# Four-layer graph network with gated, relational and hyperbolic attention layers

A Trainium2 kernel in raw Bass, and a series of changes to it. Each change is traced through the code, then its result is given.

`sort_edges` groups the edge records by node tile, scatters them to DRAM by indirect DMA and loads them into `g.rec`, with one tile number in `g.pair_tile` for every two columns of 128 edges. `aggregate` then runs `LOOPS` = 52 turns of `RING` = 4 slots with `GRP` = 4 columns each: the scalar engine copies row indices and edge ends into ring buffers, and gpsimd gathers table rows by indirect DMA. The vector engine builds one-hot matrices in `hot`, the tensor engine multiplies them with `rows` into two PSUM banks per slot, and the vector engine adds both results into `acc` at the tile that `g.pair_tile` names. The semaphores `staged`, `landed[r]`, `hot_ready`, `summed`, `added` and `psum_free` order these engines. `neighbour_max` and `attend` walk the same columns with rings of their own, for the per-head extreme and for the weighted sums of the attention layer.

## The inputs

The reference program's inputs, by name, type and shape:

~~~text
x: float32 [3125, 256]
src: int32 [100000]
dst: int32 [100000]
edge_type_8: int32 [100000]
edge_weight: float32 [100000]
edge_weight_n2: float32 [100000]
L0_gnn_gamma: float32 [256]
L0_gnn_beta: float32 [256]
L0_gnn_W_in: float32 [256, 256]
L0_gnn_b_in: float32 [256]
L0_gnn_W_out: float32 [256, 256]
L0_gnn_b_out: float32 [256]
L0_gnn_W_x2i: float32 [512, 512]
L0_gnn_b_x2i: float32 [512]
L0_gnn_W_h2h: float32 [256, 512]
L1_gnn_basis: float32 [4, 256, 256]
L1_gnn_w_comp: float32 [8, 4]
L1_gnn_bias: float32 [256]
L2_gnn_W: float32 [256, 256]
L2_gnn_b_lin: float32 [256]
L2_gnn_att: float32 [4, 128]
L2_gnn_b_conv: float32 [256]
L3_gnn_weight: float32 [8, 256, 256]
L3_gnn_bias: float32 [256]
~~~

## The kernel

This version passes the check below. Parts that the changes do not touch are left out, as marked.

~~~python
from contextlib import ExitStack
import numpy as np
import concourse.bass as bass
from concourse import mybir
F32 = mybir.dt.float32
BF16 = mybir.dt.bfloat16
I32 = mybir.dt.int32
I16 = mybir.dt.int16
ALU = mybir.AluOpType
ACT = mybir.ActivationFunctionType
AX = mybir.AxisListType
P = 128
N = 3125
E = 100000
D = 256
R = 8
NB = 4
H = 4
DH = D // H
T = -(-N // P)
NP = T * P
LAST = N - (T - 1) * P
BUCKETS = T + 1
B32 = 32
GRP = 4
RING = 4
BODY = GRP * RING
EC = -(-E // (P * BODY)) * BODY
EH = EC // 2
PAIRS = -(-E // (2 * P)) + T
CH = -(-2 * PAIRS // BODY) * BODY
CHP = -(-(P * EC + BUCKETS * (2 * P - 1)) // (2 * P)) * 2 + GRP
LOOPS = CH // BODY
EPS = 1e-5
MAXN = 1.0 - 0.004
LARGEST = float(np.float32(1.0 - 1e-7))
STEP = 2.0 ** 100
class Count:
    def __init__(self, eng, sem):
        self.eng, self.sem, self.n, self.base, self.k = eng, sem, 0, None, 0
    def step(self, ins):
        ins.then_inc(self.sem, 1)
        if self.base is None:
            self.n += 1
        else:
            self.k += 1
    def value(self):
        return self.n if self.base is None else self.base + self.k
    def wait(self, but=0):
        self.eng.wait_ge(self.sem, self.value() - but)
    def enter(self, i, per):
# ... lines 52 to 56 left out
class Mem:
    def __init__(self, nc, ctx, tag):
        self.nc, self.ctx, self.tag, self.sems = nc, ctx, tag, []
        ctx.callback(self.clear)
# ... lines 61 to 64 left out
    def sb(self, name, shape, dt=F32):
        return self.ctx.enter_context(self.nc.sbuf_tensor(f"{self.tag}_{name}", shape, dt))
    def ps(self, name, shape, dt=F32):
        return self.ctx.enter_context(self.nc.psum_tensor(f"{self.tag}_{name}", shape, dt))
    def sem(self, name):
        self.sems.append(self.nc.alloc_semaphore(f"{self.tag}_{name}"))
        return self.sems[-1]
class Shared:
    pass
def make_constants(nc, g):
    with ExitStack() as ctx:
# ... lines 76 to 79 left out
        block = ctx.enter_context(nc.Block())
        @block.gpsimd
        def _(pool):
            nc.gpsimd.iota(nums[:], [[1, CHP]], base=0, channel_multiplier=0).then_inc(made, 1)
            nc.gpsimd.iota(pair_nums[:], [[2 * P, CHP // 2]], base=0, channel_multiplier=0).then_inc(made, 1)
            nc.gpsimd.memset(g.ident[:], 0.0).then_inc(made, 1)
            nc.gpsimd.memset(g.earlier[:], 1.0).then_inc(made, 1)
            nc.gpsimd.memset(g.ones_b[:], 1.0)
            nc.gpsimd.memset(g.ones_f[:], 1.0)
            pool.wait_ge(made, 4)
            nc.gpsimd.tensor_copy(g.iota[:], nums[:])
            nc.gpsimd.tensor_copy(g.pair_start[:], pair_nums[:])
            nc.gpsimd.tensor_copy(g.iota_b[:], nums[:, 0:P])
            nc.gpsimd.affine_select(out=g.ident[:], in_=g.ident[:], compare_op=ALU.not_equal, fill=1.0,
                                    base=0, pattern=[[-1, P]], channel_multiplier=1).then_inc(made, 1)
            pool.wait_ge(made, 5)
            nc.gpsimd.tensor_copy(g.ident_b[:], g.ident[:])
            nc.gpsimd.affine_select(out=g.earlier[:], in_=g.earlier[:], compare_op=ALU.is_gt, fill=0.0,
                                    base=0, pattern=[[1, P]], channel_multiplier=-1)
def sort_edges(nc, g, a, h_dram):
    src, dst, etype, w_in, w_out = (a[n] for n in ("src", "dst", "edge_type_8", "edge_weight", "edge_weight_n2"))
    rec_dram = [nc.dram_tensor(f"records_by_{k}", (P * CHP, 4), F32) for k in ("dst", "src")]
    with ExitStack() as ctx:
# ... lines 103 to 163 left out
        def _(sp):
# ... lines 165 to 179 left out
            for k in range(2):
                for r in range(RING):
                    sp.wait_ge(landed[r], 16 * GRP * steps * (k + 1))
                sp.dma_start(g.rec[k][:].rearrange("p c w -> p (c w)"),
                             rec_dram[k].ap().rearrange("(p c) w -> p (c w)", p=P)).then_inc(rec_in, 16)
# ... lines 185 to 187 left out
        def _(dve):
# ... lines 189 to 195 left out
            c.step(nc.vector.memset(empty, 0.0))
            c.wait()
            nc.vector.memset(empty[:, :, 2], -1.0).then_inc(filled, 1)
            nc.vector.memset(zeros[:], 0.0)
            dve.wait_ge(edges_in, 160)
            for k in range(2):
# ... lines 202 to 206 left out
                c.step(nc.vector.scalar_tensor_tensor(rank, other[:], float(R), e_type[:], ALU.mult, ALU.add))
                c.wait()
                c.step(nc.vector.tensor_copy(tile_b[:], tile_no))
                nc.vector.tensor_copy(rec[:, :, 2], local)
                c.step(nc.vector.tensor_scalar(rec[:, :, 1], rank, float(N * R - 1), None, ALU.min))
                c.wait()
                if k:
                    dve.wait_ge(ranked, BUCKETS * k)
                for b in range(BUCKETS):
                    nc.vector.tensor_scalar(hot_of[b], tile_b[:], float(b), None,
                                            ALU.is_equal).then_inc(hot_ready, 1)
                dve.wait_ge(totaled, k + 1)
                for h in range(2):
                    c.step(nc.vector.tensor_tensor_scan(
                        running[:, h * EH:(h + 1) * EH], total[0:B32, h, 0:EH], zeros[:],
                        0.0 if h == 0 else running[:, EH - 1:EH], ALU.add, ALU.max))
                    c.wait()
                c.step(nc.vector.tensor_scalar(sizes_i[:, 0:1], running[:, EC - 1:EC], float(2 * P - 1), None, ALU.add))
                c.wait()
                c.step(nc.vector.tensor_scalar(sizes_i[:, 1:2], sizes_i[:, 0:1], 8, 8, ALU.arith_shift_right,
                                               ALU.arith_shift_left))
                c.wait()
                c.step(nc.vector.tensor_copy(sizes[:, 0:1], sizes_i[:, 1:2]))
                c.wait()
                dve.sem_inc(sized, 1)
                dve.wait_ge(based, k + 1)
                c.step(nc.vector.tensor_copy(sizes[:, 1:2], ranks[0:B32, 0, 0, 0:1]))
                c.wait()
                c.step(nc.vector.tensor_tensor(sizes[:, 2:3], sizes[:, 0:1], sizes[:, 1:2], ALU.add))
                for h in range(2):
                    cols = slice(h * EH, (h + 1) * EH)
                    c.step(nc.vector.scalar_tensor_tensor(running[:, cols], running[:, cols], sizes[:, 1:2],
                                                          total[0:B32, h, 0:EH], ALU.add, ALU.subtract))
                c.wait()
                c.step(nc.vector.tensor_scalar(passed[:], g.pair_start[0:B32, :], sizes[:, 2:3], None, ALU.is_ge))
                c.step(nc.vector.tensor_copy(parts[0:B32, :], running))
                c.wait()
                c.step(nc.vector.tensor_tensor(rest_of, running, parts[0:B32, :], ALU.subtract))
                c.wait()
                c.step(nc.vector.tensor_copy(middle[:], rest_of))
                c.wait()
                nc.vector.tensor_copy(parts[B32:2 * B32, :], middle[:])
                c.step(nc.vector.tensor_tensor(rest_of, rest_of, middle[:], ALU.subtract))
                c.wait()
                nc.vector.tensor_copy(parts[2 * B32:3 * B32, :], rest_of).then_inc(split, 1)
                dve.wait_ge(tiled, k + 1)
                nc.vector.tensor_scalar(g.pair_tile[k][:], ranks[:, 1, 1, 0:CHP // 2], float(T), None,
                                        ALU.min).then_inc(picked, 1)
                if k == 0:
                    c.step(nc.vector.memset(pos, 0.0))
                    c.wait()
                for b in range(BUCKETS):
                    dve.wait_ge(ranked, BUCKETS * k + b + 1)
                    if b:
                        dve.wait_ge(picked, (BUCKETS + 1) * k + b + 1)
                    nc.vector.copy_predicated(pos.rearrange("p (h c) -> p h c", h=2),
                                              hot_of[b].bitcast(I16).rearrange("p (h c) -> p h c", h=2),
                                              ranks[:, b % 2, :, 0:EH]).then_inc(picked, 1)
                dve.wait_ge(picked, (BUCKETS + 1) * (k + 1))
                c.step(nc.vector.tensor_copy(pos_i, pos))
                c.wait()
                nc.vector.tensor_scalar(tile_no, pos_i, 7, None, ALU.arith_shift_right)
                c.step(nc.vector.tensor_scalar(local, pos_i, P - 1, None, ALU.bitwise_and))
                c.wait()
                c.step(nc.vector.scalar_tensor_tensor(place[k][:], local, float(CHP), tile_no, ALU.mult,
                                                      ALU.add))
                c.wait()
                dve.sem_inc(placed, 1)
            v = Vector(nc, dve, c, roots)
            dve.wait_ge(summed, 1)
            v.ts(mean[:], p_mean[:, 0, 0:D], 1.0 / N, ALU.mult)
            v.tt(g.h, g.x[:], over_tiles(mean[:]), ALU.subtract)
            dve.wait_ge(emptied, 32)
            nc.vector.tensor_tensor(g.tmp, g.h, g.h, ALU.mult).then_inc(squared, 1)
            dve.wait_ge(summed, 2)
            v.ts(var[:], p_mean[:, 1, 0:D], 1.0 / N, ALU.mult, EPS, ALU.add)
            v.sqrt(rstd[:], var[:], tmp[:])
# ... lines 284 to 289 left out
        def _(pe):
            pe.wait_ge(masks, 8)
            for k in range(2):
                for b in range(BUCKETS):
                    pe.wait_ge(hot_ready, BUCKETS * k + b + 1)
                    for h in range(2):
                        last = nc.tensor.matmul(total[0:B32, h, 0:EH], row_of[:, B32 - 1 - b:2 * B32 - 1 - b],
# ... lines 297 to 299 left out
                nc.tensor.matmul(ranks[0:B32, 0, 0, 0:1], below[:], sizes[:, 0:1],
                                 start=True, stop=True).then_inc(based, 1)
                pe.wait_ge(split, k + 1)
                nc.tensor.matmul(ranks[:, 1, 1, 0:CHP // 2], g.ones_b[0:B32, :], passed[:],
                                 start=True, stop=True).then_inc(tiled, 1)
                for b in range(BUCKETS):
                    pe.wait_ge(picked, (BUCKETS + 1) * k + b)
# ... lines 307 to 314 left out
            for t in range(T):
                last = nc.tensor.matmul(p_mean[:, 0, 0:D], g.ones_f[:], g.x[:, t, :], start=t == 0, stop=t == T - 1)
            last.then_inc(summed, 1)
            pe.wait_ge(masked, 2)
            pe.wait_ge(squared, 1)
            for t in range(T):
                last = nc.tensor.matmul(p_mean[:, 1, 0:D], ones_last[:] if t == T - 1 else g.ones_f[:],
                                        g.tmp[:, t, :], start=t == 0, stop=t == T - 1)
            last.then_inc(summed, 1)
        @block.scalar
        def _(act):
            def stage(k, at, r):
                s = slice(r * GRP, (r + 1) * GRP)
                nc.scalar.copy(ring_place[:, s], place[k][:, bass.ds(at, GRP)])
                nc.scalar.copy(ring_rec[:, s, :], records[k][:, bass.ds(at, GRP), :]).then_inc(staged, 1)
            for k in range(2):
                act.wait_ge(placed, k + 1)
                if k:
                    roots.root(act, rstd[:], var[:])
                for r in range(RING):
                    if k:
                        act.wait_ge(landed[r], 16 * GRP * steps)
                    stage(k, r * GRP, r)
                with act.Fori(1, steps) as i:
                    for r in range(RING):
                        act.wait_ge(landed[r], i * (16 * GRP) + 16 * GRP * steps * k)
                        stage(k, i * BODY + r * GRP, r)
        @block.gpsimd
        def _(pool):
            nc.gpsimd.memset(row_of[:], 0.0).then_inc(masks, 1)
            nc.gpsimd.memset(pick[:], 0.0).then_inc(masks, 1)
            nc.gpsimd.memset(below[:], 1.0).then_inc(masks, 1)
            pool.wait_ge(masks, 3)
            nc.gpsimd.memset(row_of[:, B32 - 1:B32], 1.0).then_inc(masks, 1)
            for n in range(3):
                pool.wait_ge(masks, 4 + n)
# ... lines 351 to 354 left out
            nc.gpsimd.affine_select(out=below[:], in_=below[:], compare_op=ALU.is_gt, fill=0.0,
                                    base=0, pattern=[[1, B32]], channel_multiplier=-1).then_inc(masks, 1)
            nc.gpsimd.memset(ones_last[:], 1.0).then_inc(masked, 1)
            pool.wait_ge(masked, 1)
            nc.gpsimd.affine_select(out=ones_last[:], in_=ones_last[:], compare_op=ALU.is_gt, fill=0.0,
                                    base=LAST, pattern=[[0, P]], channel_multiplier=-1).then_inc(masked, 1)
            pool.wait_ge(emptied, 32)
            for k in range(2):
                with pool.Fori(0, steps) as i:
                    for r in range(RING):
                        pool.wait_ge(staged, i * RING + (r + 1 + RING * steps * k))
                        pool.sem_inc(tick, 1)
                        for j in range(r * GRP, (r + 1) * GRP):
                            pool.indirect_dma_start(rec_dram[k].ap(), bass.IndirectOffsetOnAxis(
                                ap=ring_place[:, j:j + 1], axis=0), ring_rec[:, j, :], None).then_inc(landed[r], 16)
def aggregate(nc, g, tag, k, table, words, word, acc, weighted, ones_column):
    width = words + ones_column
    with ExitStack() as ctx:
        m = Mem(nc, ctx, tag)
        rows = m.sb("rows", [P, BODY, width])
        hot = m.sb("hot", [P, BODY, P])
        ring_row = m.sb("ring_row", [P, BODY], I32)
        ring_end = m.sb("ring_end", [P, BODY, 2])
        sums = m.ps("sums", [P, 2 * RING, 512])
        ready = m.sem("ready")
        staged = m.sem("staged")
        tick = m.sem("tick")
        hot_ready = m.sem("hot_ready")
        summed = m.sem("summed")
        psum_free = m.sem("psum_free")
        added = m.sem("added")
        landed = [m.sem(f"landed_{r}") for r in range(RING)]
        block = ctx.enter_context(nc.Block())
        @block.scalar
        def _(act):
            def stage(at, r):
                s = slice(r * GRP, (r + 1) * GRP)
                nc.scalar.copy(ring_row[:, s], g.rec[k][:, bass.ds(at, GRP), word])
                nc.scalar.copy(ring_end[:, s, :], g.rec[k][:, bass.ds(at, GRP), 2:4]).then_inc(staged, 1)
            for r in range(RING):
                stage(r * GRP, r)
            with act.Fori(1, LOOPS) as i:
                for r in range(RING):
                    act.wait_ge(summed, i * RING + (r + 1 - RING))
                    stage(i * BODY + r * GRP, r)
        @block.gpsimd
        def _(pool):
            if ones_column:
                nc.gpsimd.memset(rows[:, :, words:width], 1.0).then_inc(ready, 1)
            with pool.Fori(0, LOOPS) as i:
                for r in range(RING):
                    pool.wait_ge(staged, i * RING + (r + 1))
                    pool.sem_inc(tick, 1)
                    for j in range(r * GRP, (r + 1) * GRP):
                        pool.indirect_dma_start(rows[:, j, 0:words], None, table, bass.IndirectOffsetOnAxis(
                            ap=ring_row[:, j:j + 1], axis=0)).then_inc(landed[r], 16)
        @block.tensor
        def _(pe):
            if ones_column:
                pe.wait_ge(ready, 1)
            with pe.Fori(0, LOOPS) as i:
                for r in range(RING):
                    pe.wait_ge(landed[r], i * (16 * GRP) + 16 * GRP)
                    pe.wait_ge(hot_ready, i * RING + (r + 1))
                    pe.wait_ge(psum_free, i * RING + (r + 1))
                    for q in range(GRP):
                        j = r * GRP + q
                        last = nc.tensor.matmul(sums[:, 2 * r + q // 2, 0:width], hot[:, j, :], rows[:, j, :],
                                                start=q % 2 == 0, stop=q % 2 == 1)
                    last.then_inc(summed, 1)
        @block.vector
        def _(dve):
            def build(i, r):
                dve.wait_ge(staged, i * RING + (r + 1))
                s = slice(r % RING * GRP, (r % RING + 1) * GRP)
                if weighted:
                    for j in range(s.start, s.stop):
                        last = nc.vector.tensor_scalar(hot[:, j, :], g.iota[:, 0:P], ring_end[:, j, 0:1],
                                                       ring_end[:, j, 1:2], ALU.is_equal, ALU.mult)
                else:
                    last = nc.vector.tensor_tensor(
                        hot[:, s, :], g.iota[:, 0:P].unsqueeze(1).broadcast_to([P, GRP, P]),
                        ring_end[:, s, 0].unsqueeze(2).broadcast_to([P, GRP, P]), ALU.is_equal)
                last.then_inc(hot_ready, 1)
            def turn_of(i, last_turn):
                tiles = tiles_of(nc, mybir.EngineType.DVE, g.pair_tile[k], i * (BODY // 2), BODY // 2)
                for r in range(RING):
                    if not (last_turn and r >= RING - 2):
                        build(i, r + 2)
                    dve.wait_ge(summed, i * RING + (r + 1))
                    for q in range(2):
                        if not (isinstance(i, int) and i + r + q == 0):
                            dve.wait_ge(added, i * (2 * RING) + (2 * r + q))
                        at = acc[:, bass.ds(tiles[2 * r + q], 1), 0:width].rearrange("p t d -> p (t d)")
                        nc.vector.tensor_tensor(at, sums[:, 2 * r + q, 0:width], at, ALU.add).then_inc(added, 1)
                    dve.wait_ge(added, i * (2 * RING) + (2 * r + 2))
                    dve.sem_inc(psum_free, 1)
            dve.sem_inc(psum_free, RING)
            build(0, 0)
            build(0, 1)
            turn_of(0, False)
            with dve.Fori(1, LOOPS - 1) as i:
                turn_of(i, False)
            turn_of(LOOPS - 1, True)
class Vector:
    def __init__(self, nc, dve, count, roots=None):
        self.nc, self.dve, self.c, self.roots, self.asked = nc, dve, count, roots, 0
    def did(self, ins):
        self.c.step(ins)
        self.c.wait()
    def ts(self, out, x, s0, op0, s1=None, op1=ALU.bypass):
        self.did(self.nc.vector.tensor_scalar(out, x, s0, s1, op0, op1))
    def tt(self, out, x, y, op):
# ... lines 468 to 488 left out
    def __init__(self, nc, m):
        self.nc, self.asked, self.given, self.k = nc, m.sem("root_asked"), m.sem("root_given"), 0
# ... lines 491 to 494 left out
class NormTiles:
    def __init__(self, m):
        self.stats = m.sb("stats", [P, T, 6])
        self.mean, self.var, self.tmp, self.root = (m.sb(n, [P, T]) for n in ("ln_mean", "ln_var", "ln_tmp", "ln_root"))
def in_pairs(eng, count, body):
    with eng.Fori(0, count // 2) as u:
        body(u * 2, 0)
        body(u * 2 + 1, 1)
    if count % 2:
        body(count - 1, (count - 1) % 2)
def in_turns(eng, body):
    body(0)
    with eng.Fori(1, LOOPS - 1) as i:
        body(i)
    body(LOOPS - 1)
def tiles_of(nc, engine, pair_tile, first, count):
    return nc.values_load_multi_w_load_instructions(
        pair_tile[0:1, bass.ds(first, count)], engines=[engine], min_val=0, max_val=T,
        skip_runtime_bounds_check_because="sort_edges counts them up from 0 and cuts them off at T")[1]
# ... lines 514 to 519 left out
def normalise(nc, g, ln, dve, c, v):
# ... lines 521 to 525 left out
    c.leave(T)
    c.wait()
    v.tt(mean[:], stats[:, :, 1], stats[:, :, 4], ALU.add)
    v.tt(tmp[:], stats[:, :, 1], stats[:, :, 4], ALU.subtract)
# ... lines 530 to 563 left out
        def _(sp):
            sp.wait_ge(cleared, 1)
            for n, w in enumerate(("L0_gnn_W_in_T", "L0_gnn_W_out_T")):
                sp.dma_start(w_first[:, n, :, :], a[w].rearrange("(s p) i -> p s i", p=P)).then_inc(loaded, 16)
            sp.dma_start(w_x[:], a["L0_gnn_W_x2i"].rearrange("(s p) i -> p s i", p=P)).then_inc(loaded, 16)
            sp.dma_start(w_all[:, 4:6, :], a["L0_gnn_W_h2h"].rearrange("(s p) i -> p s i", p=P)).then_inc(loaded, 16)
            for n, b in enumerate(("L0_gnn_b_in", "L0_gnn_b_out")):
                for s in range(2):
                    sp.dma_start(b_cols[:, 2 * n + s, n:n + 1],
                                 a[b][s * P:(s + 1) * P].rearrange("(p a) -> p a", a=1)).then_inc(loaded, 16)
            sp.dma_start(b_x[:], a["L0_gnn_b_x2i"].rearrange("(a d) -> a d", a=1)).then_inc(loaded, 16)
# ... lines 575 to 600 left out
            def step(t, b):
                transposes(t + 1, 1 - b)
                products(t, b)
# ... lines 604 to 609 left out
            def stage(t, b):
                nc.scalar.copy(tile[:, b, 0, :], g.acc[:, bass.ds(t, 1), 0:D].rearrange("p t d -> p (t d)")).then_inc(staged, 1)
                nc.scalar.copy(tile[:, b, 1, :], g.acc2[:, bass.ds(t, 1), 0:D].rearrange("p t d -> p (t d)")).then_inc(staged, 1)
# ... lines 613 to 620 left out
            def step(t, b):
                back_of(t + 1, 1 - b)
                stage(t + 2, b)
                tanhs(t, b)
# ... lines 625 to 648 left out
            def stage(t, b):
                nc.vector.tensor_copy(side[:, b, :], sides[:, bass.ds(t, 1), :].rearrange("p t d -> p (t d)")).then_inc(staged, 1)
                nc.vector.tensor_copy(tile[:, b, 2, :], g.h[:, bass.ds(t, 1), :].rearrange("p t d -> p (t d)")).then_inc(staged, 1)
# ... lines 652 to 665 left out
            def step(t, b):
                back_of(t + 1, 1 - b)
                stage(t + 2, b)
                update(t, b)
# ... lines 670 to 720 left out
        def _(pool):
            if not relational:
                pool.wait_ge(loaded, loads)
                for s in range(2):
                    nc.gpsimd.tensor_copy(mix[:, s, :].rearrange("p (j b) -> p j b", b=NB),
                                          comp[:].unsqueeze(1).broadcast_to([P, P // NB, NB])).then_inc(made, 1)
                pool.wait_ge(made, 2)
                for s in range(2):
                    v = mix[:, s, :].rearrange("p (j b) -> p j b", b=NB)
                    nc.gpsimd.affine_select(out=v, in_=v, compare_op=ALU.is_ge, fill=0.0, base=P * s,
                                            pattern=[[-R, P // NB], [0, NB]], channel_multiplier=1).then_inc(made, 1)
                pool.wait_ge(made, 4)
                for s in range(2):
                    v = mix[:, s, :].rearrange("p (j b) -> p j b", b=NB)
                    nc.gpsimd.affine_select(out=v, in_=v, compare_op=ALU.is_ge, fill=0.0, base=R - 1 - P * s,
                                            pattern=[[R, P // NB], [0, NB]], channel_multiplier=-1).then_inc(made, 1)
# ... lines 737 to 761 left out
        def _(act):
            act.sem_inc(low_out, 1)
            def tile_work(t, q, refill):
                act.wait_ge(turn, t + 1)
                nc.scalar.copy(turned[:], p_t[:]).then_inc(back, 1)
                act.wait_ge(product, t * 2 + 1)
                if refill is not None:
                    act.wait_ge(stored[q], refill)
                nc.scalar.copy(table[:, q, 0:4, :], p_o[:, 0:2, :, :].rearrange("p a b d -> p (a b) d")
                               ).then_inc(low_out, 1)
            for q in range(2):
                tile_work(q, q, None)
            with act.Fori(1, T // 2) as i:
                for q in range(2):
                    tile_work(i * 2 + q, q, i * 16)
            tile_work(T - 1, 0, 16 * (T // 2))
# ... lines 778 to 809 left out
        def _(act):
            roots.root(act, ln.root[:], ln.var[:])
        @block.sync
        def _(sp):
            sp.dma_start(bias[:], row_of_all(bias_ap)).then_inc(loaded, 16)
            if out is not None:
                sp.wait_ge(ready, 1)
                sp.dma_start(out[0:(T - 1) * P, :].rearrange("(t p) d -> p t d", p=P), g.x[:, 0:T - 1, :]
                             ).then_inc(stored, 16)
                sp.dma_start(out[(T - 1) * P:N, :], g.x[0:LAST, T - 1, :]).then_inc(stored, 16)
                sp.wait_ge(stored, 32)
        @block.vector
        def _(dve):
            c = Count(dve, vec)
            v = Vector(nc, dve, c, roots)
            dve.wait_ge(loaded, 16)
            acc = g.acc[:, 0:T, 0:D]
            v.tt(acc, acc, over_tiles(bias[:]), ALU.add)
            v.ts(acc, acc, 0.0, ALU.max)
            v.tt(g.x[:], g.x[:], acc, ALU.add)
            normalise(nc, g, ln, dve, c, v)
            dve.sem_inc(ready, 1)
def hyperbolic_prepare(nc, g, a, lx_dram, msg_dram, sj_dram):
    with ExitStack() as ctx:
# ... lines 834 to 873 left out
        def _(pe):
            pe.wait_ge(loaded, 48)
            with pe.Fori(0, T) as t:
                pe.wait_ge(staged, t + 1)
                for q in range(2):
                    last = nc.tensor.transpose(p_t[:, q, :], tile[:, q * P:(q + 1) * P], g.ident[:])
                last.then_inc(turn, 1)
                pe.wait_ge(back, t + 1)
                pe.wait_ge(copied, t + 1)
                for q in range(2):
                    last = nc.tensor.matmul(p_w[:, 0:D], turned[:, q, :], w[:, q, :], start=q == 0, stop=q == 1)
                last.then_inc(product, 1)
        @block.scalar
        def _(act):
            act.sem_inc(copied, 1)
            with act.Fori(0, T) as t:
                act.wait_ge(turn, t + 1)
                nc.scalar.copy(turned[:], p_t[:, 0:2, :]).then_inc(back, 1)
                act.wait_ge(product, t + 1)
                nc.scalar.copy(y[:, bass.ds(t, 1), :].rearrange("p t d -> p (t d)"), p_w[:, 0:D]).then_inc(copied, 1)
            roots.root(act, b["nb"][:], b["bb"][:])
            roots.root(act, s["nx"][:], s["xx"][:])
# ... lines 896 to 906 left out
        def _(dve):
# ... lines 908 to 939 left out
            S = {n: t[:] for n, t in s.items()}
# ... lines 941 to 1001 left out
            dve.wait_ge(lx_in, 128)
            y4 = y.rearrange("p t (h d) -> p t h d", h=H)
            tmp4 = tmp.rearrange("p t (h d) -> p t h d", h=H)
            for lo, out in ((0, g.si), (DH, g.sj)):
                for h in range(H):
                    v.tt(tmp4[:, :, h, :], y4[:, :, h, :], over_tiles(att[:, h, lo:lo + DH]), ALU.mult)
                v.row_sum(out[:].rearrange("p t h -> p (t h)"), tmp.rearrange("p t (h d) -> p (t h) d", h=H))
            dve.sem_inc(scored, 1)
def neighbour_max(nc, g, sj_dram):
    PER = GRP * 2
    with ExitStack() as ctx:
        m = Mem(nc, ctx, "nmax")
        rows = m.sb("rows", [P, BODY, H])
        ring_row = m.sb("ring_row", [P, BODY], I32)
        away = m.sb("away", [P, BODY, P])
        short = m.sb("short", [P, 2, H, P])
        minus_local = m.sb("minus_local", [P, CHP])
        four = m.sb("four", [P, H, P])
        best = m.sb("best", [P, T, H])
        tmp = m.sb("tmp", [P, T, H])
        rest = m.sb("rest", [P, (T + 1) * 2 * H])
        p_t = m.ps("p_t", [P, 2, H, P])
        staged, tick, taken, vec, copied, turn, reduced, placed, away_ready = (m.sem(n) for n in (
            "staged", "tick", "taken", "vec", "copied", "turn", "reduced", "placed", "away_ready"))
        landed = [m.sem(f"landed_{r}") for r in range(RING)]
# ... lines 1027 to 1029 left out
        def _(act):
            def stage(at, r):
                nc.scalar.copy(ring_row[:, r * GRP:(r + 1) * GRP],
                               g.rec[0][:, bass.ds(at, GRP), 0]).then_inc(staged, 1)
            act.wait_ge(placed, 1)
            def distance(at, r):
                for q in range(GRP):
                    last = nc.scalar.activation(away[:, r * GRP + q, :], g.iota[:, 0:P], ACT.Abs, scale=STEP,
                                                bias=minus_local[:, bass.ds(at + q, 1)])
                last.then_inc(away_ready, 1)
            for r in range(RING):
                stage(r * GRP, r)
                distance(r * GRP, r)
            with act.Fori(1, LOOPS) as i:
                for r in range(RING):
                    act.wait_ge(taken, i * (RING * PER) + (r + 1 - RING) * PER)
                    stage(i * BODY + r * GRP, r)
                    distance(i * BODY + r * GRP, r)
            act.wait_ge(taken, LOOPS * RING * PER)
            act.sem_inc(turn, 1)
            with act.Fori(0, T) as t:
                act.wait_ge(turn, t + 1)
                nc.scalar.copy(four[:].rearrange("p h n -> p (h n)"),
                               low[:, bass.ds(t, 1), :, :].rearrange("p t h n -> p (t h n)")).then_inc(copied, 1)
        @block.gpsimd
        def _(pool):
            with pool.Fori(0, LOOPS) as i:
                for r in range(RING):
                    pool.wait_ge(staged, i * RING + (r + 1))
                    pool.sem_inc(tick, 1)
                    for j in range(r * GRP, (r + 1) * GRP):
                        pool.indirect_dma_start(rows[:, j, :], None, sj_dram.ap(), bass.IndirectOffsetOnAxis(
                            ap=ring_row[:, j:j + 1], axis=0)).then_inc(landed[r], 16)
        @block.tensor
        def _(pe):
            with pe.Fori(0, T) as t:
                pe.wait_ge(copied, t + 1)
                pe.wait_ge(reduced, t + 1)
                for h in range(H):
                    last = nc.tensor.transpose(p_t[:, 0, h, :], four[:, h, :], g.ident[:])
                last.then_inc(turn, 1)
        @block.vector
        def _(dve):
            c = Count(dve, vec)
            v = Vector(nc, dve, c)
            nc.vector.tensor_scalar(minus_local[:], g.rec[0][:, :, 2], -STEP, None, ALU.mult).then_inc(placed, 1)
            v.did(nc.vector.memset(g.big[:, 0:(T + 1) * H * P], STEP))
            t = Count(dve, taken)
            def shorten(r, q):
                t.step(nc.vector.tensor_tensor(
                    short[:, q % 2, :, :], away[:, r * GRP + q, :].unsqueeze(1).broadcast_to([P, H, P]),
                    rows[:, r * GRP + q, :].unsqueeze(2).broadcast_to([P, H, P]), ALU.subtract))
            def turn_of(i):
                t.enter(i, RING * PER)
                tiles = tiles_of(nc, mybir.EngineType.DVE, g.pair_tile[0], i * (BODY // 2), BODY // 2)
                for r in range(RING):
                    dve.wait_ge(away_ready, i * RING + (r + 1))
                    dve.wait_ge(landed[r], i * (16 * GRP) + 16 * GRP)
                    if not (isinstance(i, int) and i + r == 0):
                        t.wait()
                    shorten(r, 0)
                    for q in range(GRP):
                        if q < GRP - 1:
                            if q:
                                t.wait()
                            shorten(r, q + 1)
                        t.wait(1 if q < GRP - 1 else 0)
                        at = low[:, bass.ds(tiles[2 * r + q // 2], 1), :, :].rearrange("p t h n -> p (t h) n")
                        t.step(nc.vector.tensor_tensor(at, short[:, q % 2, :, :], at, ALU.min))
            turn_of(0)
            with dve.Fori(1, LOOPS) as i:
                turn_of(i)
            t.leave(LOOPS)
            t.wait()
            dve.sem_inc(reduced, 1)
            with dve.Fori(0, T) as t:
                dve.wait_ge(turn, t + 2)
                nc.vector.tensor_reduce(best[:, bass.ds(t, 1), :].rearrange("p t h -> p (t h)"), p_t[:, 0, :, :],
                                        AX.X, ALU.min).then_inc(reduced, 1)
            dve.wait_ge(reduced, T + 1)
            si, top = g.sm[:, 0:T, 0:H], g.sm[:, 0:T, H:2 * H]
# ... lines 1111 to 1123 left out
def attend(nc, g, msg_dram):
    W = D + H
    PARTS = 3 * 2 * H
    with ExitStack() as ctx:
# ... lines 1128 to 1146 left out
        def _(pool):
            with pool.Fori(0, LOOPS) as i:
                for r in range(RING):
                    pool.wait_ge(staged, i * RING + (r + 1))
                    pool.sem_inc(tick, 1)
                    for j in range(r * GRP, (r + 1) * GRP):
                        pool.indirect_dma_start(rows[:, j, :], None, msg_dram.ap(), bass.IndirectOffsetOnAxis(
                            ap=ring_row[:, j:j + 1], axis=0)).then_inc(landed[r], 16)
        @block.scalar
        def _(act):
            def stage(at, r):
                nc.scalar.copy(ring_row[:, r * GRP:(r + 1) * GRP],
                               g.rec[0][:, bass.ds(at, GRP), 0]).then_inc(staged, 1)
            for r in range(RING):
                stage(r * GRP, r)
            def back_of(i, r):
                act.wait_ge(turn, i * RING + (r + 1))
                nc.scalar.copy(hot_t[:, r % 2, :, :], p_t[:, r % 2, 0:GRP, :]).then_inc(back, 1)
            def widen(i, r):
                act.wait_ge(hot_ready, i * RING + (r + 1))
                s = slice((r % RING) * GRP, (r % RING + 1) * GRP)
                nc.scalar.copy(hot[:, s, :], hot_b[:, s, :]).then_inc(widened, 1)
            def turn_of(i, first=False, last=False):
                for r in range(RING):
                    if not (last and r == RING - 1):
                        back_of(i, r + 1)
                        widen(i, r + 1)
                    act.wait_ge(alphas, i * RING + (r + 1))
                    nc.scalar.activation(weighted[:, r * GRP:(r + 1) * GRP, D:W], alpha[:, r % 2, :, :],
                                         ACT.Exp).then_inc(exps, 1)
                    if not (first and r == 0 or last and r > 0):
                        act.wait_ge(ready, i * RING + r)
                        stage(i * BODY + ((r - 1) * GRP + BODY), (r - 1) % RING)
            back_of(0, 0)
            widen(0, 0)
            turn_of(0, first=True)
            with act.Fori(1, LOOPS - 1) as i:
                turn_of(i)
            turn_of(LOOPS - 1, last=True)
        @block.tensor
        def _(pe):
            def turn_over(i, r):
                pe.wait_ge(hot_ready, i * RING + (r + 1))
                for q in range(GRP):
                    last = nc.tensor.transpose(p_t[:, r % 2, q, :], hot_b[:, (r % RING) * GRP + q, :], g.ident_b[:])
                last.then_inc(turn, 1)
            def look(i, r, tiles):
                pe.wait_ge(back, i * RING + (r + 1))
                for q in range(GRP):
# ... lines 1196 to 1198 left out
                last.then_inc(looked, 1)
            def turn_of(i, last_turn=False):
                tiles = tiles_of(nc, mybir.EngineType.PE, g.pair_tile[0], i * (BODY // 2) + 2, BODY // 2)
                for r in range(RING):
                    n = i * RING + (r + 1)
                    if not (last_turn and r >= RING - 2):
                        turn_over(i, r + 2)
                    if not (last_turn and r == RING - 1):
                        look(i, r + 1, tiles[2 * r:2 * r + 2])
                    pe.wait_ge(widened, n)
                    pe.wait_ge(ready, n)
                    pe.wait_ge(psum_free, n)
                    for q in range(GRP):
                        last = nc.tensor.matmul(sums[:, 2 * (r % 2) + q // 2, 0:W], hot[:, r * GRP + q, :],
                                                weighted[:, r * GRP + q, :], start=q % 2 == 0, stop=q % 2 == 1)
                    last.then_inc(summed, 1)
            turn_over(0, 0)
            look(0, 0, tiles_of(nc, mybir.EngineType.PE, g.pair_tile[0], 0, 2))
# ... lines 1217 to 1230 left out
            def build(i, r):
                for q in range(GRP):
                    one_hot(i, r, q)
# ... lines 1234 to 1293 left out
def hyperbolic_finish(nc, g, a, msg_dram, o_dram):
    W = D + H
# ... lines 1296 to 1309 left out
        def _(sp):
            sp.dma_start(bias[:], row_of_all(a["L2_gnn_b_conv"])).then_inc(loaded, 16)
            sp.dma_start(y, msg_dram.ap()[:, 0:D].rearrange("(t p) d -> p t d", p=P)).then_inc(loaded, 16)
            sp.wait_ge(divided, 1)
            for h in range(H):
                sp.dma_start(flat[h * N:h * N + (T - 1) * P, :].rearrange("(t p) d -> p t d", p=P),
                             y[:, 0:T - 1, h * DH:(h + 1) * DH]).then_inc(out_stored, 16)
                sp.dma_start(flat[h * N + (T - 1) * P:(h + 1) * N, :],
                             y[0:LAST, T - 1, h * DH:(h + 1) * DH]).then_inc(out_stored, 16)
            sp.wait_ge(out_stored, 128)
            sp.dma_start(y[:, 0:T - 1, :], o_dram.ap()[0:(T - 1) * P, :].rearrange("(t p) d -> p t d", p=P)
                         ).then_inc(out_in, 16)
            sp.dma_start(y[0:LAST, T - 1, :], o_dram.ap()[(T - 1) * P:N, :]).then_inc(out_in, 16)
        @block.scalar
        def _(act):
            act.wait_ge(alphas, 1)
            nc.scalar.activation(own[:], own[:], ACT.Exp).then_inc(exps, 1)
            roots.root(act, norm[:], square[:])
            act.wait_ge(norms, 1)
            nc.scalar.activation(t1[:], norm[:], ACT.Tanh).then_inc(tanhs, 1)
            roots.root(act, ln.root[:], ln.var[:])
# ... lines 1331 to 1367 left out
def build(nc, a, out):
    dram = lambda name, shape: nc.dram_tensor(name, shape, F32)
# ... lines 1370 to 1372 left out
    msg_dram, sj_dram = dram("messages", (NP, D + H)), dram("scores", (NP, H))
    with ExitStack() as ctx:
        m = Mem(nc, ctx, "g")
        g = Shared()
        g.iota = m.sb("iota", [P, CHP])
        g.pair_start = m.sb("pair_start", [P, CHP // 2])
        g.ident = m.sb("ident", [P, P])
        g.ident_b = m.sb("ident_b", [P, P], BF16)
        g.iota_b = m.sb("iota_b", [P, P], BF16)
        g.earlier = m.sb("earlier", [P, P], BF16)
        g.ones_b = m.sb("ones_b", [P, P], BF16)
        g.ones_f = m.sb("ones_f", [P, P])
        g.rec = [m.sb(f"rec_{k}", [P, CHP, 4]) for k in range(2)]
        g.pair_tile = [m.sb(f"pair_tile_{k}", [P, CHP // 2], I32) for k in range(2)]
        make_constants(nc, g)
        g.x = m.sb("x", [P, T, D])
        g.acc = m.sb("acc", [P, T + 1, D + H])
        g.si, g.sj = m.sb("si", [P, T, H]), m.sb("sj", [P, T, H])
        g.sm = m.sb("sm", [P, T + 1, 2 * H])
# ... lines 1392 to 1412 left out
        relu_update(nc, g, "relu3", a["L3_gnn_bias"], out=out)
def clear(nc, parts):
    with ExitStack() as ctx:
        block = ctx.enter_context(nc.Block())
        @block.vector
        def _(dve):
            for part in parts:
                nc.vector.memset(part, 0.0)
_TURNED = {"L0_gnn_W_in": "L0_gnn_W_in_T", "L0_gnn_W_out": "L0_gnn_W_out_T", "L2_gnn_W": "L2_gnn_W_T"}
def kernel(**inputs):
# ... lines 1423 to 1428 left out
    for name, a in inputs.items():
# ... lines 1430 to 1433 left out
        args[name] = nc.dram_tensor(f"in_{name}", a.shape, _mybir.dt.from_np(a.dtype), kind="ExternalInput").ap()
    out = nc.dram_tensor("out_0", (N, D), F32, kind="ExternalOutput").ap()
# ... lines 1436 to 1438 left out
~~~

## The check

Each version is built for the chip and then run in the instruction-level simulator with its race detector on. The run must end, and the outputs must be finite and agree with the reference within bounds. A version can fail by a data race (a PSUM bank conflict among them), a semaphore race, a deadlock, NaN or inf, wrong values, a read of memory that it has not written, or a refusal by the build. The simulator fills memory that was never written with NaN and refuses most reads of bytes that still belong to an earlier tile.

## Change 1, to the kernel above

~~~diff
--- before.py
+++ after.py
@@ -369,13 +369,15 @@
                                 ap=ring_place[:, j:j + 1], axis=0), ring_rec[:, j, :], None).then_inc(landed[r], 16)
 def aggregate(nc, g, tag, k, table, words, word, acc, weighted, ones_column):
     width = words + ones_column
+    ring = 2 * RING if width * 2 <= 512 else RING
+    body, loops = ring * GRP, CH // (ring * GRP)
     with ExitStack() as ctx:
         m = Mem(nc, ctx, tag)
-        rows = m.sb("rows", [P, BODY, width])
-        hot = m.sb("hot", [P, BODY, P])
-        ring_row = m.sb("ring_row", [P, BODY], I32)
-        ring_end = m.sb("ring_end", [P, BODY, 2])
-        sums = m.ps("sums", [P, 2 * RING, 512])
+        rows = m.sb("rows", [P, body, width])
+        hot = m.sb("hot", [P, body, P])
+        ring_row = m.sb("ring_row", [P, body], I32)
+        ring_end = m.sb("ring_end", [P, body, 2])
+        sums = m.ps("sums", [P, 2 * ring, 8 * 512 // (2 * ring)])
         ready = m.sem("ready")
         staged = m.sem("staged")
         tick = m.sem("tick")
@@ -383,7 +385,7 @@
         summed = m.sem("summed")
         psum_free = m.sem("psum_free")
         added = m.sem("added")
-        landed = [m.sem(f"landed_{r}") for r in range(RING)]
+        landed = [m.sem(f"landed_{r}") for r in range(ring)]
         block = ctx.enter_context(nc.Block())
         @block.scalar
         def _(act):
@@ -391,19 +393,19 @@
                 s = slice(r * GRP, (r + 1) * GRP)
                 nc.scalar.copy(ring_row[:, s], g.rec[k][:, bass.ds(at, GRP), word])
                 nc.scalar.copy(ring_end[:, s, :], g.rec[k][:, bass.ds(at, GRP), 2:4]).then_inc(staged, 1)
-            for r in range(RING):
+            for r in range(ring):
                 stage(r * GRP, r)
-            with act.Fori(1, LOOPS) as i:
-                for r in range(RING):
-                    act.wait_ge(summed, i * RING + (r + 1 - RING))
-                    stage(i * BODY + r * GRP, r)
+            with act.Fori(1, loops) as i:
+                for r in range(ring):
+                    act.wait_ge(summed, i * ring + (r + 1 - ring))
+                    stage(i * body + r * GRP, r)
         @block.gpsimd
         def _(pool):
             if ones_column:
                 nc.gpsimd.memset(rows[:, :, words:width], 1.0).then_inc(ready, 1)
-            with pool.Fori(0, LOOPS) as i:
-                for r in range(RING):
-                    pool.wait_ge(staged, i * RING + (r + 1))
+            with pool.Fori(0, loops) as i:
+                for r in range(ring):
+                    pool.wait_ge(staged, i * ring + (r + 1))
                     pool.sem_inc(tick, 1)
                     for j in range(r * GRP, (r + 1) * GRP):
                         pool.indirect_dma_start(rows[:, j, 0:words], None, table, bass.IndirectOffsetOnAxis(
@@ -425,8 +427,8 @@
         @block.vector
         def _(dve):
             def build(i, r):
-                dve.wait_ge(staged, i * RING + (r + 1))
-                s = slice(r % RING * GRP, (r % RING + 1) * GRP)
+                dve.wait_ge(staged, i * ring + (r + 1))
+                s = slice(r % ring * GRP, (r % ring + 1) * GRP)
                 if weighted:
                     for j in range(s.start, s.stop):
                         last = nc.vector.tensor_scalar(hot[:, j, :], g.iota[:, 0:P], ring_end[:, j, 0:1],
@@ -437,25 +439,25 @@
                         ring_end[:, s, 0].unsqueeze(2).broadcast_to([P, GRP, P]), ALU.is_equal)
                 last.then_inc(hot_ready, 1)
             def turn_of(i, last_turn):
-                tiles = tiles_of(nc, mybir.EngineType.DVE, g.pair_tile[k], i * (BODY // 2), BODY // 2)
-                for r in range(RING):
-                    if not (last_turn and r >= RING - 2):
+                tiles = tiles_of(nc, mybir.EngineType.DVE, g.pair_tile[k], i * (body // 2), body // 2)
+                for r in range(ring):
+                    if not (last_turn and r >= ring - 2):
                         build(i, r + 2)
-                    dve.wait_ge(summed, i * RING + (r + 1))
+                    dve.wait_ge(summed, i * ring + (r + 1))
                     for q in range(2):
                         if not (isinstance(i, int) and i + r + q == 0):
-                            dve.wait_ge(added, i * (2 * RING) + (2 * r + q))
+                            dve.wait_ge(added, i * (2 * ring) + (2 * r + q))
                         at = acc[:, bass.ds(tiles[2 * r + q], 1), 0:width].rearrange("p t d -> p (t d)")
                         nc.vector.tensor_tensor(at, sums[:, 2 * r + q, 0:width], at, ALU.add).then_inc(added, 1)
-                    dve.wait_ge(added, i * (2 * RING) + (2 * r + 2))
+                    dve.wait_ge(added, i * (2 * ring) + (2 * r + 2))
                     dve.sem_inc(psum_free, 1)
-            dve.sem_inc(psum_free, RING)
+            dve.sem_inc(psum_free, ring)
             build(0, 0)
             build(0, 1)
             turn_of(0, False)
-            with dve.Fori(1, LOOPS - 1) as i:
+            with dve.Fori(1, loops - 1) as i:
                 turn_of(i, False)
-            turn_of(LOOPS - 1, True)
+            turn_of(loops - 1, True)
 class Vector:
     def __init__(self, nc, dve, count, roots=None):
         self.nc, self.dve, self.c, self.roots, self.asked = nc, dve, count, roots, 0
~~~

The change gives `aggregate` a local `ring`, doubled when `width` is at most 256, and rewrites buffers, semaphores and the scalar, gpsimd and vector loops in terms of it. Two things are to be checked: whether the tensor block's slots and waits on `landed`, `hot_ready` and `psum_free` match what the other engines signal, and whether `sums` slots sharing a bank stay independent.

A call with 256 words and no ones column has `ring` 8, `loops` 26 and 16 rows in `sums`. The tensor block keeps `pe.Fori(0, LOOPS)` and `range(RING)`: 52 turns of four, writing only rows 0 to 7.

At i = 1, r = 0 it asks for `landed[0]` at 128, `hot_ready` at 5 and `psum_free` at 5. The scalar engine restages slot 0 once `summed` is 1, so gpsimd brings `landed[0]` to 128; `build(0, 4)` makes `hot_ready` 5; `psum_free` began at 8. The matmuls refill rows 0 and 1 and raise `summed` to 5. The vector engine, at r = 4 of its first turn, waits for exactly 5 and reads `sums[:, 8, 0:width]`, which no matmul has written. The tensor block's i = 26 would also ask `landed[0]` for 1,728 of 1,664, but that lies far later.

Rows 2r and 2r + 1 share a 2 KiB bank. The first group ends before the second starts, and the PSUM page of the Trainium skill says a start clears bits, not data. That place holds.

Verdict: it reads memory that it has not written, or goes out of bounds.

Result: the version read memory that it had not written, or went out of bounds.

~~~text
RuntimeError: Attempt to read data for psum tensor rel1_sums (id: 12) accessed memory that's potentially conflicting with
  - mix_p_o (line 68, 
~~~

## Change 2, to the kernel above

This one passes the check and is taken as given; a later change starts from it.

~~~diff
--- before.py
+++ after.py
@@ -35,6 +35,8 @@
 MAXN = 1.0 - 0.004
 LARGEST = float(np.float32(1.0 - 1e-7))
 STEP = 2.0 ** 100
+FILL = 16
+FILL_AT = 272
 class Count:
     def __init__(self, eng, sem):
         self.eng, self.sem, self.n, self.base, self.k = eng, sem, 0, None, 0
@@ -86,6 +88,7 @@
             nc.gpsimd.memset(g.earlier[:], 1.0).then_inc(made, 1)
             nc.gpsimd.memset(g.ones_b[:], 1.0)
             nc.gpsimd.memset(g.ones_f[:], 1.0)
+            nc.gpsimd.memset(g.iota_fill[:], 0.0)
             pool.wait_ge(made, 4)
             nc.gpsimd.tensor_copy(g.iota[:], nums[:])
             nc.gpsimd.tensor_copy(g.pair_start[:], pair_nums[:])
@@ -1379,6 +1382,7 @@
         g.ident = m.sb("ident", [P, P])
         g.ident_b = m.sb("ident_b", [P, P], BF16)
         g.iota_b = m.sb("iota_b", [P, P], BF16)
+        g.iota_fill = m.sb("iota_fill", [P, 512 - FILL_AT], BF16)
         g.earlier = m.sb("earlier", [P, P], BF16)
         g.ones_b = m.sb("ones_b", [P, P], BF16)
         g.ones_f = m.sb("ones_f", [P, P])
~~~

## Change 3, to the kernel above

~~~diff
--- before.py
+++ after.py
@@ -369,13 +369,15 @@
                                 ap=ring_place[:, j:j + 1], axis=0), ring_rec[:, j, :], None).then_inc(landed[r], 16)
 def aggregate(nc, g, tag, k, table, words, word, acc, weighted, ones_column):
     width = words + ones_column
+    ring = 2 * RING if width * 2 <= 512 else RING
+    body, loops = ring * GRP, CH // (ring * GRP)
     with ExitStack() as ctx:
         m = Mem(nc, ctx, tag)
-        rows = m.sb("rows", [P, BODY, width])
-        hot = m.sb("hot", [P, BODY, P])
-        ring_row = m.sb("ring_row", [P, BODY], I32)
-        ring_end = m.sb("ring_end", [P, BODY, 2])
-        sums = m.ps("sums", [P, 2 * RING, 512])
+        rows = m.sb("rows", [P, body, width])
+        hot = m.sb("hot", [P, body, P])
+        ring_row = m.sb("ring_row", [P, body], I32)
+        ring_end = m.sb("ring_end", [P, body, 2])
+        sums = m.ps("sums", [P, 2 * ring, 8 * 512 // (2 * ring)])
         ready = m.sem("ready")
         staged = m.sem("staged")
         tick = m.sem("tick")
@@ -383,14 +385,13 @@
         summed = m.sem("summed")
         psum_free = m.sem("psum_free")
         added = m.sem("added")
-        landed = [m.sem(f"landed_{r}") for r in range(RING)]
+        landed = [m.sem(f"landed_{r}") for r in range(ring)]
         block = ctx.enter_context(nc.Block())
         @block.scalar
         def _(act):
             def stage(at, r):
-                s = slice(r * GRP, (r + 1) * GRP)
-                nc.scalar.copy(ring_row[:, s], g.rec[k][:, bass.ds(at, GRP), word])
-                nc.scalar.copy(ring_end[:, s, :], g.rec[k][:, bass.ds(at, GRP), 2:4]).then_inc(staged, 1)
+                nc.scalar.copy(ring_row[:, r * GRP:(r + 1) * GRP],
+                               g.rec[k][:, bass.ds(at, GRP), word]).then_inc(staged, 1)
             for r in range(RING):
                 stage(r * GRP, r)
             with act.Fori(1, LOOPS) as i:
@@ -401,9 +402,9 @@
         def _(pool):
             if ones_column:
                 nc.gpsimd.memset(rows[:, :, words:width], 1.0).then_inc(ready, 1)
-            with pool.Fori(0, LOOPS) as i:
-                for r in range(RING):
-                    pool.wait_ge(staged, i * RING + (r + 1))
+            with pool.Fori(0, loops) as i:
+                for r in range(ring):
+                    pool.wait_ge(staged, i * ring + (r + 1))
                     pool.sem_inc(tick, 1)
                     for j in range(r * GRP, (r + 1) * GRP):
                         pool.indirect_dma_start(rows[:, j, 0:words], None, table, bass.IndirectOffsetOnAxis(
@@ -412,11 +413,11 @@
         def _(pe):
             if ones_column:
                 pe.wait_ge(ready, 1)
-            with pe.Fori(0, LOOPS) as i:
-                for r in range(RING):
+            with pe.Fori(0, loops) as i:
+                for r in range(ring):
                     pe.wait_ge(landed[r], i * (16 * GRP) + 16 * GRP)
-                    pe.wait_ge(hot_ready, i * RING + (r + 1))
-                    pe.wait_ge(psum_free, i * RING + (r + 1))
+                    pe.wait_ge(hot_ready, i * ring + (r + 1))
+                    pe.wait_ge(psum_free, i * ring + (r + 1))
                     for q in range(GRP):
                         j = r * GRP + q
                         last = nc.tensor.matmul(sums[:, 2 * r + q // 2, 0:width], hot[:, j, :], rows[:, j, :],
@@ -425,8 +426,8 @@
         @block.vector
         def _(dve):
             def build(i, r):
-                dve.wait_ge(staged, i * RING + (r + 1))
-                s = slice(r % RING * GRP, (r % RING + 1) * GRP)
+                dve.wait_ge(staged, i * ring + (r + 1))
+                s = slice(r % ring * GRP, (r % ring + 1) * GRP)
                 if weighted:
                     for j in range(s.start, s.stop):
                         last = nc.vector.tensor_scalar(hot[:, j, :], g.iota[:, 0:P], ring_end[:, j, 0:1],
@@ -437,25 +438,25 @@
                         ring_end[:, s, 0].unsqueeze(2).broadcast_to([P, GRP, P]), ALU.is_equal)
                 last.then_inc(hot_ready, 1)
             def turn_of(i, last_turn):
-                tiles = tiles_of(nc, mybir.EngineType.DVE, g.pair_tile[k], i * (BODY // 2), BODY // 2)
-                for r in range(RING):
-                    if not (last_turn and r >= RING - 2):
+                tiles = tiles_of(nc, mybir.EngineType.DVE, g.pair_tile[k], i * (body // 2), body // 2)
+                for r in range(ring):
+                    if not (last_turn and r >= ring - 2):
                         build(i, r + 2)
-                    dve.wait_ge(summed, i * RING + (r + 1))
+                    dve.wait_ge(summed, i * ring + (r + 1))
                     for q in range(2):
                         if not (isinstance(i, int) and i + r + q == 0):
-                            dve.wait_ge(added, i * (2 * RING) + (2 * r + q))
+                            dve.wait_ge(added, i * (2 * ring) + (2 * r + q))
                         at = acc[:, bass.ds(tiles[2 * r + q], 1), 0:width].rearrange("p t d -> p (t d)")
                         nc.vector.tensor_tensor(at, sums[:, 2 * r + q, 0:width], at, ALU.add).then_inc(added, 1)
-                    dve.wait_ge(added, i * (2 * RING) + (2 * r + 2))
+                    dve.wait_ge(added, i * (2 * ring) + (2 * r + 2))
                     dve.sem_inc(psum_free, 1)
-            dve.sem_inc(psum_free, RING)
+            dve.sem_inc(psum_free, ring)
             build(0, 0)
             build(0, 1)
             turn_of(0, False)
-            with dve.Fori(1, LOOPS - 1) as i:
+            with dve.Fori(1, loops - 1) as i:
                 turn_of(i, False)
-            turn_of(LOOPS - 1, True)
+            turn_of(loops - 1, True)
 class Vector:
     def __init__(self, nc, dve, count, roots=None):
         self.nc, self.dve, self.c, self.roots, self.asked = nc, dve, count, roots, 0
~~~

The change sizes `aggregate`'s buffers and its gpsimd, tensor and vector loops by a local `ring`, and reduces `stage` to the `ring_row` copy. Two things are to be checked: whether the scalar block's loops fill the `ring_row` slots in the order and count that `staged` waiters assume, and whether `ring_end` holds the current records when `build` reads it.

The scalar block keeps `range(RING)`, `LOOPS` and `BODY`. With `width` above 256, `ring` is 4, `body` is 16 and `loops` is 52, so slots and counts agree. With `ring` 8, gpsimd at r = 4 waits for `staged` 5, which the scalar block gives at its i = 1, r = 0 by rewriting `ring_row[:, 0:4]`; columns 16 to 19 are never staged. That is a fault, but the fifth increment needs `summed` at 1, hence `hot_ready` at 1, hence a finished `build(0, 0)`.

`build(0, 0)` itself waits only for `staged` at 1, and the first `ring_row` copy gives that. It then reads `ring_end[:, j, 0:1]` and `ring_end[:, j, 1:2]`, or `ring_end[:, s, 0]`, for columns 0 to 3. `aggregate` is printed whole: `ring_end` is allocated and read there, and with the second copy of `stage` gone no instruction writes it.

With either `ring`, the first one-hot of the first call therefore reads bytes that nothing wrote under this tensor. They hold what an earlier user of the space left, and a chip would sum the wrong rows.

Verdict: it reads memory that it has not written, or goes out of bounds.

Result: the version read memory that it had not written, or went out of bounds.

~~~text
RuntimeError: Attempt to read data for sbuf tensor in_ring_end (id: 57) accessed memory that's potentially conflicting with
  - sort_hots (line 66, 
~~~

## Change 4, on top of change 2

~~~diff
--- before.py
+++ after.py
@@ -417,9 +417,12 @@
                 pe.wait_ge(ready, 1)
             with pe.Fori(0, LOOPS) as i:
                 for r in range(RING):
+                    pe.wait_ge(psum_free, i * RING + (r + 1))
+                    for q in range(FILL):
+                        nc.tensor.matmul(sums[:, 2 * r + q % 2, FILL_AT:512], g.ident_b[:], g.iota_fill[:],
+                                         start=True, stop=True)
                     pe.wait_ge(landed[r], i * (16 * GRP) + 16 * GRP)
                     pe.wait_ge(hot_ready, i * RING + (r + 1))
-                    pe.wait_ge(psum_free, i * RING + (r + 1))
                     for q in range(GRP):
                         j = r * GRP + q
                         last = nc.tensor.matmul(sums[:, 2 * r + q // 2, 0:width], hot[:, j, :], rows[:, j, :],
~~~

The change moves the tensor engine's `psum_free` wait in `aggregate` ahead of the `landed` and `hot_ready` waits and issues `FILL` matmuls into `sums[:, ..., FILL_AT:512]` after it. Two things are to be checked: whether `psum_free` shows both banks drained before the fill writes them, and whether the fill leaves columns `0:width` and their accumulation groups correct in every call.

`psum_free` starts at 4. For slot r of a turn the vector engine adds one only after `dve.wait_ge(added, i * (2 * RING) + (2 * r + 2))`, which covers its reads of both `sums` rows 2r and 2r + 1. The tensor engine asks for i * 4 + r + 1, so for i ≥ 1 it needs slot r's release in turn i − 1. That release needs `summed` at (i − 1) * 4 + r + 1, from matmuls already issued, so the earlier wait closes no circle. A row of 512 floats is one 2 KiB bank, and the fills touch only those two drained banks.

The 16 fills put eight into each bank, at columns 272 to 511. All of them precede the slot's four real matmuls. The first real matmul in each bank has `start=True`, which clears the written bits and overwrites `0:width`, and the second accumulates with no fill between them, whatever `width` is.

MATMULs complete in program order, as the TensorE page of the Trainium skill states, so `last.then_inc(summed, 1)` also covers the fills, and no fill into a slot's two banks is in flight when the vector engine reads them.

Verdict: it passes the check.

Result: the version passed the check.
